# A change to a kernel

A Trainium2 kernel in raw Bass. Each change is traced through the code before it is run; then its result is given, and at the end why.

## The inputs

The reference program's inputs, by name, type and shape:

~~~text
L0_attn_x: float32 [2, 2048, 256]
L0_attn_Wq: float32 [256, 256]
L0_attn_Wk: float32 [256, 256]
L0_attn_Wv: float32 [256, 256]
L0_attn_Wu: float32 [256, 256]
L0_attn_Wo: float32 [256, 256]
L0_ffn_W_r: float32 [256, 256]
L0_ffn_W_k: float32 [256, 256]
L0_ffn_W_v: float32 [256, 256]
L0_ffn_mu_r: float32 [256]
L0_ffn_mu_k: float32 [256]
~~~

## The kernel

This version passes the check below. Parts that the changes do not touch are left out, as marked.

~~~python
from contextlib import ExitStack
import concourse.bass as bass
from concourse import mybir
F32 = mybir.dt.float32
F32R = mybir.dt.float32r
I32 = mybir.dt.int32
ALU = mybir.AluOpType
ACT = mybir.ActivationFunctionType
AX_X = mybir.AxisListType.X
P = 128
D = 256
HALVES = D // P
HEAD = 16
TILES = 4
BLOCK = TILES * P
ROW = TILES * D
BANK = 512
LN_EPS = 1e-5
NORM_EPS = 1e-12
RSQRT_MAGIC = 0x5F3759DF
NEWTON_STEPS = 3
WEIGHTS = ("ffn_k", "ffn_r", "ffn_v", "k", "v", "u", "q")
PHASE1_FFN = ("ffn_r", "ffn_v")
PLAIN = ("ffn_r", "ffn_v", "o")
def macaron(nc, x, w_t, mu_r, mu_k, out):
    tokens = x.shape[0]
    batches, seq = 2, tokens // 2
    NB = tokens // BLOCK
    BB = seq // BLOCK
    assert x.shape[1] == D and seq % BLOCK == 0 and NB == batches * BB
    with ExitStack() as ctx:
        def sb(name, shape, dt=F32):
            return ctx.enter_context(nc.sbuf_tensor(name, shape, dt))
        def sem(name):
            return ctx.enter_context(nc.semaphore(name))
        xs = sb("xs", [P, NB * ROW])
# ... lines 37 to 58 left out
        kv_bd = sb("kv_bd", [P, NB * D])
# ... lines 60 to 62 left out
        mix = sb("mix", [P, 2, HALVES, BLOCK])
        mix_k_hi = sb("mix_k_hi", [P, HALVES, BLOCK], F32R)
        mix_k_lo = sb("mix_k_lo", [P, HALVES, BLOCK], F32R)
        act_k = sb("act_k", [P, HALVES, BLOCK])
# ... lines 67 to 78 left out
        with ExitStack() as phase1_memory:
            def sb1(name, shape):
                return phase1_memory.enter_context(nc.sbuf_tensor(name, shape, F32R))
# ... lines 82 to 92 left out
        mix_hi, mix_lo = (mix_k_hi, mix_r_hi), (mix_k_lo, mix_r_lo)
        w_parts = {name: (*w_both, slice(n * D, (n + 1) * D)) for n, name in enumerate(split_both)}
        w_parts |= {name: (*w_ffn1, slice(n * D, (n + 1) * D)) for n, name in enumerate(PHASE1_FFN)}
        ps01 = ctx.enter_context(nc.psum_tensor("ps01", [P, 2, BANK], F32))
        ps23 = ctx.enter_context(nc.psum_tensor("ps23", [P, 2, BANK], F32))
        ps45 = ctx.enter_context(nc.psum_tensor("ps45", [P, 2, BANK], F32))
        ps67 = ctx.enter_context(nc.psum_tensor("ps67", [P, 2, BANK], F32))
# ... lines 100 to 117 left out
        s_mix_hi = [sem(f"s_{rk}hi") for rk in "kr"]
        s_mix_lo = [sem(f"s_{rk}lo") for rk in "kr"]
        s_k = sem("s_k")
        s_r = sem("s_r")
        s_relu_k = sem("s_relu_k")
        s_act_k = sem("s_act_k")
        s_act_hi = sem("s_act_hi")
        s_act_lo = sem("s_act_lo")
        s_gate = sem("s_gate")
        s_f = sem("s_f")
# ... lines 128 to 137 left out
        s_relu_q = sem("s_relu_q")
# ... lines 139 to 142 left out
        s_kv_bd = sem("s_kv_bd")
# ... lines 144 to 150 left out
        s_gout = sem("s_gout")
        s_gt = sem("s_gt")
        s_g = sem("s_g")
        s_wo = sem("s_wo")
        s_x2 = sem("s_x2")
        s_x3 = sem("s_x3")
        s_out = sem("s_out")
        NEWTON_OPS = 3 + 3 * NEWTON_STEPS - 1
        def row(tile, block, start=0, n=ROW):
            return tile[:, bass.ds(block * ROW + start, n)]
        block = ctx.enter_context(nc.Block())
        def load_weights(eng, which):
            for n in which:
                eng.dma_start(w_raw[:, n, :, :], w_t[WEIGHTS[n]].rearrange("(c p) e -> p c e", p=P)
                              ).then_inc(s_w_in[n], 16)
        @block.sync
        def _(sp):
            def load_x(b):
                if b > 0:
                    sp.wait_ge(s_x_in, b * 16)
                sp.dma_start(row(xs, b).rearrange("p (t d) -> p t d", t=TILES),
                             x[bass.ds(b * BLOCK, BLOCK), :].rearrange("(t p) d -> p t d", p=P)
                             ).then_inc(s_x_in, 16)
            def load_q(j):
                sp.wait_ge(s_relu_q, (j + 1) * HALVES)
                if j > 0:
                    sp.wait_ge(s_o, j * 2)
                sp.dma_start(q_blk[:], row(q_store, j)).then_inc(s_q_back, 16)
            def load_plain(name):
                sp.dma_start(w_plain[name], w_t[name].rearrange("(c p) e -> p c e", p=P)).then_inc(s_plain, 16)
            def store_x(b):
                sp.wait_ge(s_x3, (b + 1) * 2)
                sp.dma_start(out[bass.ds(b * BLOCK, BLOCK), :].rearrange("(t p) d -> p t d", p=P),
                             row(xs, b).rearrange("p (t d) -> p t d", t=TILES)).then_inc(s_out, 16)
            load_x(0)
            load_weights(sp, range(2, len(WEIGHTS)))
            for b in range(1, NB):
                load_x(b)
            load_q(0)
            sp.wait_ge(s_f, 2 * NB)
            for name in PLAIN:
                load_plain(name)
            for j in range(1, 3):
                load_q(j)
            for j in range(3, NB):
                load_q(j)
                store_x(j - 3)
            for b in range(NB - 3, NB):
                store_x(b)
            sp.wait_ge(s_out, 16 * NB)
        @block.gpsimd
        def _(pool):
# ... lines 203 to 205 left out
            nc.gpsimd.memset(zeros[:], 0.0).then_inc(s_const, 1)
            pool.wait_ge(s_const, 4)
            nc.gpsimd.affine_select(out=ident[:], in_=ident[:], compare_op=ALU.not_equal, fill=1.0, base=0,
                                    pattern=[[-1, P]], channel_multiplier=1).then_inc(s_const, 1)
            by_head = head_mask[:].rearrange("p (h e) -> p h e", e=HEAD)
            nc.gpsimd.affine_select(out=by_head, in_=by_head, compare_op=ALU.is_ge, fill=0.0, base=0,
                                    pattern=[[-HEAD, P // HEAD], [0, HEAD]],
                                    channel_multiplier=1).then_inc(s_const, 1)
            pool.wait_ge(s_const, 6)
            nc.gpsimd.affine_select(out=by_head, in_=by_head, compare_op=ALU.is_ge, fill=0.0, base=HEAD - 1,
                                    pattern=[[HEAD, P // HEAD], [0, HEAD]],
                                    channel_multiplier=-1).then_inc(s_const, 1)
            def ln_scales(kind, n, first=False):
                pool.wait_ge(s_mv[kind], (n + 1) * TILES)
                nc.gpsimd.tensor_tensor(neg_mean[kind][:], zeros[:], meanvar[kind][:, :, 0],
                                        ALU.subtract).then_inc(s_pool[kind], 1)
                nc.gpsimd.tensor_scalar(var_eps[kind][:], meanvar[kind][:, :, 1], 1.0, LN_EPS,
                                        ALU.mult, ALU.add).then_inc(s_pool[kind], 1)
                pool.wait_ge(s_pool[kind], (n + 1) * 2)
                if not first:
                    pool.wait_ge(s_xn[kind], n * TILES)
                nc.gpsimd.tensor_tensor(rstd[kind][:], var_eps[kind][:], minus_half[:],
                                        ALU.pow).then_inc(s_ln[kind], 1)
                pool.wait_ge(s_ln[kind], n * 2 + 1)
                nc.gpsimd.tensor_tensor(shift[kind][:], neg_mean[kind][:], rstd[kind][:],
                                        ALU.mult).then_inc(s_ln[kind], 1)
            def mix_low(rk, f, first=False):
                for h in range(HALVES):
                    pool.wait_ge(s_mix_hi[rk], f * 2 + h + 1)
                    if not first and h == 0:
                        pool.wait_ge((s_k, s_r)[rk], f * 2)
                    nc.gpsimd.tensor_tensor(mix_lo[rk][:, h, :], mix[:, rk, h, :],
                                            mix_hi[rk][:, h, :].bitcast(F32),
                                            ALU.subtract).then_inc(s_mix_lo[rk], 1)
            def square_k(f):
                for h in range(HALVES):
                    pool.wait_ge(s_act_hi, f * 2 + h + 1)
                    nc.gpsimd.tensor_tensor(act_k[:, h, :], act_k[:, h, :], act_k[:, h, :],
                                            ALU.mult).then_inc(s_act_k, 1)
            def act_low(f, first=False):
                for h in range(HALVES):
                    pool.wait_ge(s_act_k, f * 2 + h + 1)
                    if not first and h == 0:
                        pool.wait_ge(s_f, f * 2)
                    nc.gpsimd.tensor_tensor(act_lo[:, h, :], act_k[:, h, :],
                                            act_hi[:, h, :].bitcast(F32), ALU.subtract).then_inc(s_act_lo, 1)
            def scale_gate(j, first=False):
                pool.wait_ge(s_rn, j + 1)
                if not first:
                    pool.wait_ge(s_gout, j * 2)
                nc.gpsimd.tensor_tensor(scale_u[:].rearrange("p (n e) -> p n e", e=HEAD),
                                        row(silu_u, j).rearrange("p (n e) -> p n e", e=HEAD),
                                        head_rn[:].unsqueeze(2).to_broadcast([P, heads, HEAD]),
                                        ALU.mult).then_inc(s_scale_u, 1)
            def add_ffn2(f):
                b = f - NB
                for n in range(2):
                    pool.wait_ge(s_gated, f * 2 + n + 1)
                    xb = row(xs, b, n * BANK, BANK)
                    nc.gpsimd.tensor_tensor(xb, xb, gate[:, n, :], ALU.add).then_inc(s_x3, 1)
            ln_scales("A", 0, first=True)
            mix_low(0, 0, first=True)
            ln_scales("A", 1)
            mix_low(1, 0, first=True)
            square_k(0)
            act_low(0, first=True)
            mix_low(0, 1)
            ln_scales("B", 0, first=True)
            mix_low(1, 1)
            with pool.Fori(1, NB - 1) as i:
                square_k(i)
                ln_scales("A", i + 1)
                act_low(i)
                mix_low(0, i + 1)
                ln_scales("B", i)
                mix_low(1, i + 1)
            square_k(NB - 1)
            act_low(NB - 1)
            ln_scales("B", NB - 1)
            scale_gate(0, first=True)
            ln_scales("A", NB)
            scale_gate(1)
            mix_low(0, NB)
            with pool.Fori(2, NB) as j:
                scale_gate(j)
                ln_scales("A", j + (NB - 1))
                add_ffn2(j + (NB - 2))
                mix_low(0, j + (NB - 1))
            ln_scales("A", 2 * NB - 1)
            add_ffn2(2 * NB - 2)
            mix_low(0, 2 * NB - 1)
            add_ffn2(2 * NB - 1)
        @block.scalar
        def _(act):
            load_weights(act, range(2))
            act.dma_start(mu[:, 0, :], mu_k).then_inc(s_mu_in, 16)
            act.dma_start(mu[:, 1, :], mu_r).then_inc(s_mu_in, 16)
            def split_weights(lo, hi):
                for n in range(lo, hi):
                    act.wait_ge(s_w_in[n], 16)
                    w_hi, _, cols = w_parts[WEIGHTS[n]]
                    nc.scalar.activation(w_hi[:, :, cols], w_raw[:, n, :, :], ACT.Identity,
                                         scale=0.5 if WEIGHTS[n] == "ffn_v" else 1.0).then_inc(s_w_hi, 1)
            def normalize(kind, n, b, first=False):
                act.wait_ge(s_ln[kind], (n + 1) * 2)
                if not first:
                    act.wait_ge(s_t[kind], n * HALVES)
                for t in range(TILES):
                    nc.scalar.activation(xn[kind][:, t, :], row(xs, b, t * D, D), ACT.Identity,
                                         bias=shift[kind][:, t:t + 1],
                                         scale=rstd[kind][:, t:t + 1]).then_inc(s_xn[kind], 1)
            def previous(f, rk, h):
                act.wait_ge(s_xt, f * 2 + h + 1)
                nc.scalar.activation(mix[:, rk, h, :], xt[:, h, 0:BLOCK], ACT.Copy,
                                     scale=one_mu[:, rk, h:h + 1]).then_inc(s_prev, 1)
            def previous_k(f, first=False):
                if first:
                    act.wait_ge(s_keep, 4)
                else:
                    act.wait_ge(s_mix, f * 4)
                    nc.scalar.activation(xt[:, :, 0:1], xt[:, :, BLOCK:BLOCK + 1], ACT.Copy,
                                         scale=keep[:, bass.ds(f, 1)]).then_inc(s_halo, 1)
                    act.wait_ge(s_halo, f * 1)
                    act.wait_ge(s_mix_lo[0], f * 2)
                for h in range(HALVES):
                    act.wait_ge(s_t["A"], f * 2 + h + 1)
                    nc.scalar.activation(xt[:, h, 1:1 + BLOCK], ps23[:, h, :], ACT.Identity).then_inc(s_xt, 1)
                    previous(f, 0, h)
            def previous_r(f, s_used=None):
                if s_used is not None:
                    act.wait_ge(s_used, f * 2)
                for h in range(HALVES):
                    previous(f, 1, h)
            def mix_high(f, rk, first=False):
                if not first:
                    act.wait_ge((s_k, s_r)[rk], f * 2)
                for h in range(HALVES):
                    act.wait_ge(s_mix, f * 4 + rk * 2 + h + 1)
                    nc.scalar.activation(mix_hi[rk][:, h, :], mix[:, rk, h, :],
                                         ACT.Identity).then_inc(s_mix_hi[rk], 1)
            def relu_k(f, h):
                act.wait_ge(s_k, f * 2 + h + 1)
                nc.scalar.activation(act_k[:, h, :], ps23[:, h, :], ACT.Relu).then_inc(s_relu_k, 1)
            def square_high(f, h):
                act.wait_ge(s_relu_k, f * 2 + h + 1)
                nc.scalar.activation(act_hi[:, h, :], act_k[:, h, :], ACT.Square).then_inc(s_act_hi, 1)
            def activate_k(f, first=False):
                if not first:
                    act.wait_ge(s_act_lo, f * 2)
                relu_k(f, 0)
                if not first:
                    act.wait_ge(s_f, f * 2)
                square_high(f, 0)
                relu_k(f, 1)
                square_high(f, 1)
            def activate_k_plain(f):
                act.wait_ge(s_f, f * 2)
                for h in range(HALVES):
                    relu_k(f, h)
                    act.wait_ge(s_relu_k, f * 2 + h + 1)
                    nc.scalar.activation(act_k[:, h, :], act_k[:, h, :], ACT.Square).then_inc(s_act_k, 1)
            def sigmoid_r(f, s_added=None, added=0):
                for n in range(2):
                    act.wait_ge(s_r, f * 2 + n + 1)
                    if s_added is not None and n == 0:
                        act.wait_ge(s_added, added)
                    nc.scalar.activation(gate[:, n, :], ps45[:, n, :], ACT.Sigmoid).then_inc(s_gate, 1)
            def x2_high(a, ps=ps01, first=False):
                for h in range(HALVES):
                    act.wait_ge(s_t["B"], a * 2 + h + 1)
                    if not first and h == 0:
                        act.wait_ge(s_q, a * 2)
                    nc.scalar.activation(x2_hi[:, h, :], ps[:, h, :], ACT.Identity).then_inc(s_x2_hi, 1)
            def sigmoid_u(a, first=False):
                for n in range(2):
                    act.wait_ge(s_u, a * 2 + n + 1)
                    if first and n == 0:
                        act.wait_ge(s_w_lo, len(WEIGHTS))
                    nc.scalar.activation(row(silu_u, a, n * BANK, BANK), ps01[:, n, :], ACT.Sigmoid).then_inc(s_sig_u, 1)
            def relu_q(a):
                for h in range(HALVES):
                    act.wait_ge(s_q, a * 2 + h + 1)
                    nc.scalar.activation(row(q_store, a, h * BLOCK, BLOCK), ps67[:, h, :],
                                         ACT.Relu).then_inc(s_relu_q, 1)
            def square_heads(j, ps=ps67, first=False):
                for n in range(2):
                    act.wait_ge(s_o, j * 2 + n + 1)
                    if not first and n == 0:
                        act.wait_ge(s_ss, j * 2)
                    nc.scalar.activation(squares[:, n, :], ps[:, n, :], ACT.Square,
                                         scale=float(HEAD) ** -0.5).then_inc(s_sq, 1)
            def copy_g(j, ps=ps67, first=False):
                for h in range(HALVES):
                    act.wait_ge(s_gt, j * 2 + h + 1)
                    if not first and h == 0:
                        act.wait_ge(s_wo, j * 2)
                    nc.scalar.activation(g_t[:, h, :], ps[:, h, :], ACT.Identity).then_inc(s_g, 1)
            split_weights(0, 2)
            normalize("A", 0, 0, first=True)
            previous_k(0, first=True)
            previous_r(0)
            mix_high(0, 0, first=True)
            mix_high(0, 1, first=True)
            normalize("A", 1, 1)
            split_weights(2, 3)
            activate_k(0, first=True)
            sigmoid_r(0)
            previous_k(1)
            previous_r(1, s_mix_lo[1])
            mix_high(1, 0)
            mix_high(1, 1)
            split_weights(3, len(WEIGHTS))
            def phase1(i, first=False):
                normalize("B", i - 1, i - 1, first=first)
                activate_k(i)
                x2_high(i - 1, first=first)
                sigmoid_r(i, s_x1, i * 2)
                normalize("A", i + 1, i + 1)
                previous_k(i + 1)
                previous_r(i + 1, s_mix_lo[1])
                mix_high(i + 1, 0)
                sigmoid_u(i - 1, first=first)
                mix_high(i + 1, 1)
                relu_q(i - 1)
            phase1(1, first=True)
            with act.Fori(2, NB - 1) as i:
                phase1(i)
            normalize("B", NB - 2, NB - 2)
            activate_k(NB - 1)
            x2_high(NB - 2)
            sigmoid_r(NB - 1, s_x1, 2 * (NB - 1))
            square_heads(0, ps23, first=True)
            sigmoid_u(NB - 2)
            relu_q(NB - 2)
            normalize("B", NB - 1, NB - 1)
            x2_high(NB - 1, ps45)
            copy_g(0, ps23, first=True)
            sigmoid_u(NB - 1)
            square_heads(1, ps23)
            relu_q(NB - 1)
            normalize("A", NB, 0)
            copy_g(1)
            previous_k(NB)
            mix_high(NB, 0)
            square_heads(2)
            previous_r(NB, s_r)
            def phase2(j, s_added, added, last=False):
                activate_k_plain(j + (NB - 2))
                sigmoid_r(j + (NB - 2), s_added, added)
                normalize("A", j + (NB - 1), j - 1)
                copy_g(j)
                previous_k(j + (NB - 1))
                mix_high(j + (NB - 1), 0)
                if not last:
                    square_heads(j + 1)
                previous_r(j + (NB - 1), s_r)
            phase2(2, s_x1, 2 * NB)
            with act.Fori(3, NB - 1) as j:
                phase2(j, s_x3, (j - 2) * 2)
            phase2(NB - 1, s_x3, 2 * (NB - 3), last=True)
            activate_k_plain(2 * NB - 2)
# ... lines 467 to 474 left out
        def _(dve):
            nc.vector.memset(keep[:], 1.0).then_inc(s_keep, 1)
            nc.vector.memset(xt[:, :, 0:1], 0.0).then_inc(s_keep, 1)
            dve.wait_ge(s_keep, 2)
            nc.vector.memset(keep[:, 0:2 * NB:BB], 0.0).then_inc(s_keep, 1)
            dve.wait_ge(s_mu_in, 32)
            nc.vector.tensor_scalar(one_mu[:], mu[:], -1.0, 1.0, ALU.mult, ALU.add).then_inc(s_keep, 1)
            def split_weights(lo, hi):
                for n in range(lo, hi):
                    dve.wait_ge(s_w_hi, n + 1)
                    w_hi, w_lo, cols = w_parts[WEIGHTS[n]]
                    nc.vector.scalar_tensor_tensor(
                        out=w_lo[:, :, cols], in0=w_raw[:, n, :, :],
                        scalar=0.5 if WEIGHTS[n] == "ffn_v" else 1.0,
                        in1=w_hi[:, :, cols].bitcast(F32), op0=ALU.mult, op1=ALU.subtract).then_inc(s_w_lo, 1)
            def ln_stats(kind, n, b, first=False):
                col = 2 * "AB".index(kind)
                if not first:
                    dve.wait_ge(s_mv[kind], n * TILES)
                nc.vector.memset(wait_here[:, col:col + 1], 0.0)
                for t in range(TILES):
                    nc.vector.bn_stats(stats[kind][:, t, :], row(xs, b, t * D, D)).then_inc(s_bn[kind], 1)
                if not first:
                    dve.wait_ge(s_ln[kind], n * 2)
                dve.wait_ge(s_bn[kind], (n + 1) * TILES)
                nc.vector.memset(wait_here[:, col + 1:col + 2], 0.0)
                for t in range(TILES):
                    nc.vector.bn_aggr(meanvar[kind][:, t, :], stats[kind][:, t, :]).then_inc(s_mv[kind], 1)
            def mix_current(rk, f):
                for h in range(HALVES):
                    dve.wait_ge(s_prev, f * 4 + rk * 2 + h + 1)
                    m = mix[:, rk, h, :]
                    nc.vector.scalar_tensor_tensor(out=m, in0=xt[:, h, 1:1 + BLOCK], scalar=mu[:, rk, h:h + 1],
                                                   in1=m, op0=ALU.mult, op1=ALU.add).then_inc(s_mix, 1)
            def gate_ffn(f, half=False):
                for n in range(2):
                    dve.wait_ge(s_f, f * 2 + n + 1)
                    dve.wait_ge(s_gate, f * 2 + n + 1)
                    if half:
                        gated = nc.vector.scalar_tensor_tensor(out=gate[:, n, :], in0=ps45[:, n, :], scalar=0.5,
                                                               in1=gate[:, n, :], op0=ALU.mult, op1=ALU.mult)
                    else:
                        gated = nc.vector.tensor_tensor(gate[:, n, :], ps45[:, n, :], gate[:, n, :], ALU.mult)
                    gated.then_inc(s_gated, 1)
            def add_ffn1(f):
                for n in range(2):
                    dve.wait_ge(s_gated, f * 2 + n + 1)
                    xb = row(xs, f, n * BANK, BANK)
                    nc.vector.tensor_tensor(xb, xb, gate[:, n, :], ALU.add).then_inc(s_x1, 1)
            def x2_low(a, ps=ps01):
                for h in range(HALVES):
                    dve.wait_ge(s_x2_hi, a * 2 + h + 1)
                    nc.vector.tensor_tensor(x2_lo[:, h, :], ps[:, h, :], x2_hi[:, h, :].bitcast(F32),
                                            ALU.subtract).then_inc(s_x2_lo, 1)
            def keep_kv(a, first=False):
                for t in range(TILES):
                    dve.wait_ge(s_kv, a * TILES + t + 1)
                    if not first and t == 0:
                        dve.wait_ge(s_kvs, a * 1)
                    nc.vector.tensor_copy(v_tok[:, t, :], ps67[:, t % 2, D:2 * D]).then_inc(s_kv_tok, 1)
                    nc.vector.tensor_scalar(k_tok[:, t, :], ps67[:, t % 2, 0:D], 0.0, None,
                                            ALU.max).then_inc(s_kv_tok, 1)
            def silu(a, n):
                dve.wait_ge(s_sig_u, a * 2 + n + 1)
                su = row(silu_u, a, n * BANK, BANK)
                nc.vector.tensor_tensor(su, ps01[:, n, :], su, ALU.mult).then_inc(s_silu, 1)
            def keep_kv_part(a):
                dve.wait_ge(s_kvs, a + 1)
                nc.vector.tensor_copy(kv_part[:, bass.ds(a * D, D)], ps01[:, 0, 0:D]).then_inc(s_kv_part, 1)
            def sum_kv(batch):
                first = batch * BB
                part = [kv_part[:, (first + n) * D:(first + n + 1) * D] for n in range(BB)]
                dve.wait_ge(s_kv_part, first + BB)
                for n in range(1, BB):
                    if n > 1:
                        dve.wait_ge(s_sum, batch * (BB - 1) + n - 1)
                    nc.vector.tensor_tensor(part[0], part[0], part[n], ALU.add).then_inc(s_sum, 1)
            def diagonal_kv(batch, dst):
                return nc.vector.tensor_tensor(
                    dst.rearrange("p (h e) -> p h e", h=HALVES),
                    kv_part[:, batch * BB * D:(batch * BB + 1) * D].rearrange("p (h e) -> p h e", h=HALVES),
                    head_mask[:].unsqueeze(1).to_broadcast([P, HALVES, P]), ALU.mult)
            def keep_kv_of_first():
                dve.wait_ge(s_sum, BB - 1)
                dve.wait_ge(s_const, 7)
                diagonal_kv(0, kv_first[:]).then_inc(s_kv_first, 1)
            def place_kv(batch):
                dve.wait_ge(s_sum, (batch + 1) * (BB - 1))
                if batch == 0:
                    dve.wait_ge(s_t["B"], 2 * NB)
                    dve.wait_ge(s_kvs, NB)
                for n in range(BB):
                    first = (batch * BB + n) * D
                    diagonal_kv(batch, kv_bd[:, first:first + D]).then_inc(s_kv_bd, 1)
            def add_attention(j, n, ps=ps01):
                dve.wait_ge(s_wo, j * 2 + n + 1)
                xb = row(xs, j, n * BANK, BANK)
                nc.vector.tensor_tensor(xb, xb, ps[:, n, :], ALU.add).then_inc(s_x2, 1)
            def head_norms(j, attention_of=None, mix_of=None, first=False):
                for n in range(2):
                    dve.wait_ge(s_sq, j * 2 + n + 1)
                    nc.vector.tensor_reduce(head_ss[:, n * heads // 2:(n + 1) * heads // 2],
                                            squares[:, n, :].rearrange("p (g e) -> p g e", e=HEAD),
                                            AX_X, ALU.add).then_inc(s_ss, 1)
                if mix_of is not None:
                    mix_current(1, mix_of)
                dve.wait_ge(s_ss, (j + 1) * 2)
                step = [0]
                def then(ins, meanwhile=None):
                    step[0] += 1
                    ins.then_inc(s_newton, 1)
                    if meanwhile is not None:
                        meanwhile()
                    dve.wait_ge(s_newton, j * NEWTON_OPS + step[0])
                then(nc.vector.tensor_scalar(head_ss[:], head_ss[:], NORM_EPS ** 2, None, ALU.max))
                then(nc.vector.tensor_scalar(head_half, head_ss[:].bitcast(I32), 1, None,
                                             ALU.arith_shift_right))
                then(nc.vector.tensor_scalar(head_y[:].bitcast(I32), head_half, -1.0, float(RSQRT_MAGIC),
                                             ALU.mult, ALU.add))
                if not first:
                    dve.wait_ge(s_scale_u, j * 1)
                for n in range(NEWTON_STEPS):
                    last = n == NEWTON_STEPS - 1
                    then(nc.vector.tensor_tensor(head_t[:], head_y[:], head_y[:], ALU.mult))
                    then(nc.vector.scalar_tensor_tensor(out=head_t[:], in0=head_t[:], scalar=-0.5,
                                                        in1=head_ss[:], op0=ALU.mult, op1=ALU.mult))
                    y = nc.vector.scalar_tensor_tensor(out=head_rn[:] if last else head_y[:], in0=head_t[:],
                                                       scalar=1.5, in1=head_y[:], op0=ALU.add, op1=ALU.mult)
                    if last:
                        y.then_inc(s_rn, 1)
                    elif not first and attention_of is not None:
                        then(y, lambda: add_attention(attention_of, n))
                    else:
                        then(y)
                assert step[0] == NEWTON_OPS
            def gate_heads(j, ps=ps67, first=False):
                dve.wait_ge(s_scale_u, j + 1)
                if not first:
                    dve.wait_ge(s_gt, j * 2)
                for n in range(2):
                    nc.vector.tensor_tensor(gout[:, 2 * n:2 * n + 2, :],
                                            ps[:, n, :].rearrange("p (t d) -> p t d", t=2),
                                            scale_u[:, n * BANK:(n + 1) * BANK].rearrange("p (t d) -> p t d", t=2),
                                            ALU.mult).then_inc(s_gout, 1)
            def stats_of_input(f, first=False):
                dve.wait_ge(s_x_in, (f + 1) * 16)
                ln_stats("A", f, f, first=first)
            def stats_of_x1(a, first=False):
                dve.wait_ge(s_x1, (a + 1) * 2)
                ln_stats("B", a, a, first=first)
            def stats_of_x2(f, b):
                dve.wait_ge(s_x2, (b + 1) * 2)
                ln_stats("A", f, b)
            stats_of_input(0, first=True)
            split_weights(0, 2)
            stats_of_input(1)
            mix_current(0, 0)
            mix_current(1, 0)
            split_weights(2, 3)
            mix_current(0, 1)
            gate_ffn(0)
            add_ffn1(0)
            mix_current(1, 1)
            stats_of_x1(0, first=True)
            split_weights(3, len(WEIGHTS))
            def phase1(i, first=False):
                stats_of_input(i + 1)
                x2_low(i - 1)
                keep_kv(i - 1, first=first)
                mix_current(0, i + 1)
                gate_ffn(i)
                add_ffn1(i)
                silu(i - 1, 0)
                stats_of_x1(i)
                silu(i - 1, 1)
                mix_current(1, i + 1)
                keep_kv_part(i - 1)
            phase1(1, first=True)
            with dve.Fori(2, NB - 1) as i:
                phase1(i)
            sum_kv(0)
            keep_kv_of_first()
# ... lines 657 to 664 left out
            keep_kv_part(NB - 2)
            x2_low(NB - 1, ps45)
            gate_heads(0, ps23, first=True)
            keep_kv(NB - 1)
            silu(NB - 1, 0)
            silu(NB - 1, 1)
            add_attention(0, 0, ps45)
            add_attention(0, 1, ps45)
            stats_of_x2(NB, 0)
            head_norms(1)
            keep_kv_part(NB - 1)
            gate_heads(1, ps23)
            place_kv(0)
            sum_kv(1)
            place_kv(1)
            mix_current(0, NB)
            with dve.Fori(2, NB) as j:
                head_norms(j, attention_of=j - 1, mix_of=j + (NB - 2))
                stats_of_x2(j + (NB - 1), j - 1)
                gate_heads(j)
                gate_ffn(j + (NB - 2), half=True)
                mix_current(0, j + (NB - 1))
            mix_current(1, 2 * NB - 2)
            for n in range(2):
                add_attention(NB - 1, n)
            stats_of_x2(2 * NB - 1, NB - 1)
            gate_ffn(2 * NB - 2, half=True)
            mix_current(0, 2 * NB - 1)
            mix_current(1, 2 * NB - 1)
            gate_ffn(2 * NB - 1, half=True)
        @block.tensor
        def _(pe):
            def product(dst, a_hi, a_lo, b_hi, b_lo, start, stop):
                nc.tensor.matmul(dst, a_hi, b_hi, start=start, stop=False)
                nc.tensor.matmul(dst, a_hi, b_lo, start=False, stop=False)
                return nc.tensor.matmul(dst, a_lo, b_hi, start=False, stop=stop)
            def weight(name, c, start=0, n=D):
                w_hi, w_lo, cols = w_parts[name]
                cols = slice(cols.start + start, cols.start + start + n)
                return w_hi[:, c, cols], w_lo[:, c, cols]
            def token_rows(hi, lo, c, t):
                cols = slice(t * P, (t + 1) * P)
                return hi[:, c, cols], lo[:, c, cols]
            def to_features(kind, n, ps):
                for h in range(HALVES):
                    for t in range(TILES):
                        if h == 0:
                            pe.wait_ge(s_xn[kind], n * TILES + t + 1)
                        last = nc.tensor.transpose(ps[:, h, t * P:(t + 1) * P],
                                                   xn[kind][:, t, h * P:(h + 1) * P], ident[:])
                    last.then_inc(s_t[kind], 1)
            def transpose_a(f, first=False):
                if not first:
                    pe.wait_ge(s_relu_k, f * 2)
                to_features("A", f, ps23)
            def ffn_k(f):
                for m in range(HALVES):
                    for c in range(HALVES):
                        if m == 0:
                            pe.wait_ge(s_mix_hi[0], f * 2 + c + 1)
                            pe.wait_ge(s_mix_lo[0], f * 2 + c + 1)
                        last = product(ps23[:, m, :], *weight("ffn_k", c, m * P, P),
                                       mix_hi[0][:, c, :], mix_lo[0][:, c, :], c == 0, c == HALVES - 1)
                    last.then_inc(s_k, 1)
# ... lines 729 to 747 left out
            def ffn_r_plain(f):
                pe.wait_ge(s_mix, f * 4 + 4)
                pe.wait_ge(s_gated, f * 2)
                by_tiles_plain(ps45, mix[:, 1, :, :], "ffn_r", s_r)
            def ffn_v_plain(f):
                pe.wait_ge(s_act_k, f * 2 + 2)
                by_tiles_plain(ps45, act_k, "ffn_v", s_f, s_gate, f * 2 + 1)
            def ffn_r(f, first=False, tiles=range(TILES)):
                if 0 in tiles:
                    pe.wait_ge(s_mix_hi[1], f * 2 + 2)
                    pe.wait_ge(s_mix_lo[1], f * 2 + 2)
                    if not first:
                        pe.wait_ge(s_gated, f * 2)
                by_tiles(ps45, mix_hi[1], mix_lo[1], "ffn_r", s_r, tiles=tiles)
            def ffn_v(f):
                pe.wait_ge(s_act_hi, f * 2 + 2)
                pe.wait_ge(s_act_lo, f * 2 + 2)
                by_tiles(ps45, act_hi, act_lo, "ffn_v", s_f, s_gate, f * 2 + 1)
            def wait_ps01(a):
                pe.wait_ge(s_kv_part, a * 1)
                pe.wait_ge(s_silu, a * 2)
            def transpose_b(a, first=False):
                if not first:
                    wait_ps01(a)
                to_features("B", a, ps01)
# ... lines 773 to 784 left out
            def u_of_tokens(a):
                by_tiles(ps01, x2_hi, x2_lo, "u", s_u)
            def q_of_tokens(a):
                pe.wait_ge(s_kv_tok, a * 8 + 8)
                for m in range(HALVES):
                    for c in range(HALVES):
                        last = product(ps67[:, m, :], *weight("q", c, m * P, P),
                                       x2_hi[:, c, :], x2_lo[:, c, :], c == 0, c == HALVES - 1)
                    last.then_inc(s_q, 1)
            def sum_kv_of_block(a):
                pe.wait_ge(s_kv_tok, a * 8 + 8)
                pe.wait_ge(s_silu, a * 2 + 1)
                for h in range(HALVES):
                    half = slice(h * P, (h + 1) * P)
                    for t in range(TILES):
                        last = nc.tensor.matmul(ps01[:, 0, half], k_tok[:, t, half], v_tok[:, t, half],
                                                start=(t == 0), stop=(t == TILES - 1))
                last.then_inc(s_kvs, 1)
            def attend(j, ps, kv, at):
                pe.wait_ge(s_q_back, (j + 1) * 16)
                for t in range(TILES):
                    for h in range(HALVES):
                        last = nc.tensor.matmul(
                            ps[:, t // 2, (t % 2) * D + h * P:(t % 2) * D + (h + 1) * P],
                            q_blk[:, h * BLOCK + t * P:h * BLOCK + (t + 1) * P],
                            kv[:, bass.ds(at + h * P, P)], start=True, stop=True)
                    if t % 2:
                        last.then_inc(s_o, 1)
            def transpose_g(j, ps=ps67):
                pe.wait_ge(s_gout, j * 2 + 2)
                for h in range(HALVES):
                    for t in range(TILES):
                        last = nc.tensor.transpose(ps[:, h, t * P:(t + 1) * P],
                                                   gout[:, t, h * P:(h + 1) * P], ident[:])
                    last.then_inc(s_gt, 1)
            def project_out(j, ps=ps01):
                pe.wait_ge(s_g, j * 2 + 2)
                by_tiles_plain(ps, g_t, "o", s_wo)
            pe.wait_ge(s_const, 7)
# ... lines 824 to 830 left out
            def phase1(i, first=False):
                ffn_k(i)
                ffn_r(i, tiles=(0, 1))
                transpose_b(i - 1, first=first)
                ffn_r(i, tiles=(2, 3))
                if first:
                    pe.wait_ge(s_w_lo, len(WEIGHTS))
                kv_of_tokens(i - 1, first=first)
                transpose_a(i + 1)
                ffn_v(i)
                u_of_tokens(i - 1)
                q_of_tokens(i - 1)
                sum_kv_of_block(i - 1)
# ... lines 844 to 852 left out
            pe.wait_ge(s_kv_first, 1)
            pe.wait_ge(s_relu_k, 2 * NB)
            attend(0, ps23, kv_first, 0)
            u_of_tokens(NB - 2)
# ... lines 857 to 863 left out
            u_of_tokens(NB - 1)
            pe.wait_ge(s_plain, 16 * len(PLAIN))
            project_out(0, ps45)
            attend(1, ps23, kv_first, 0)
            q_of_tokens(NB - 1)
            sum_kv_of_block(NB - 1)
            pe.wait_ge(s_relu_q, 2 * NB)
            transpose_g(1)
            transpose_a(NB)
            wait_ps01(NB)
            pe.wait_ge(s_kv_bd, NB)
            with pe.Fori(2, NB) as j:
                pe.wait_ge(s_g, j * 2)
                attend(j, ps67, kv_bd, j * D)
                pe.wait_ge(s_x2, (j - 1) * 2)
                project_out(j - 1)
                ffn_k(j + (NB - 2))
                ffn_r_plain(j + (NB - 2))
                ffn_v_plain(j + (NB - 2))
                transpose_g(j)
                transpose_a(j + (NB - 1))
            pe.wait_ge(s_x2, (NB - 1) * 2)
            project_out(NB - 1)
            ffn_k(2 * NB - 2)
            ffn_r_plain(2 * NB - 2)
            ffn_v_plain(2 * NB - 2)
            transpose_a(2 * NB - 1)
            ffn_k(2 * NB - 1)
            ffn_r_plain(2 * NB - 1)
            ffn_v_plain(2 * NB - 1)
_W = {"ffn_k": "L0_ffn_W_k", "ffn_r": "L0_ffn_W_r", "ffn_v": "L0_ffn_W_v", "k": "L0_attn_Wk",
      "v": "L0_attn_Wv", "u": "L0_attn_Wu", "q": "L0_attn_Wq", "o": "L0_attn_Wo"}
def kernel(**inputs):
# ... lines 897 to 906 left out
    def dram(name):
        return nc.dram_tensor(name, arrays[name].shape, F32, kind="ExternalInput").ap()
    out = nc.dram_tensor("out_dram", arrays["x_dram"].shape, F32, kind="ExternalOutput").ap()
# ... lines 910 to 914 left out
~~~

## The check

Each version is built for the chip and then run in the instruction-level simulator with its race detector on. The run must end, and the outputs must be finite and agree with the reference within bounds. A version can fail by a data race, a semaphore race, a deadlock, NaN or inf, wrong values, a read of memory that it has not written, or a refusal by the build. The simulator fills memory that was never written with NaN and refuses most reads of bytes that still belong to an earlier tile.

## Change 1, to the kernel above

~~~diff
--- before.py
+++ after.py
@@ -229,14 +229,14 @@
                 pool.wait_ge(s_ln[kind], n * 2 + 1)
                 nc.gpsimd.tensor_tensor(shift[kind][:], neg_mean[kind][:], rstd[kind][:],
                                         ALU.mult).then_inc(s_ln[kind], 1)
-            def mix_low(rk, f, first=False):
-                for h in range(HALVES):
-                    pool.wait_ge(s_mix_hi[rk], f * 2 + h + 1)
+            def k_low(f, first=False):
+                for h in range(HALVES):
+                    pool.wait_ge(s_mix_hi[0], f * 2 + h + 1)
                     if not first and h == 0:
-                        pool.wait_ge((s_k, s_r)[rk], f * 2)
-                    nc.gpsimd.tensor_tensor(mix_lo[rk][:, h, :], mix[:, rk, h, :],
-                                            mix_hi[rk][:, h, :].bitcast(F32),
-                                            ALU.subtract).then_inc(s_mix_lo[rk], 1)
+                        pool.wait_ge(s_k, f * 2)
+                    nc.gpsimd.tensor_tensor(mix_lo[0][:, h, :], mix[:, 0, h, :],
+                                            mix_hi[0][:, h, :].bitcast(F32),
+                                            ALU.subtract).then_inc(s_mix_lo[0], 1)
             def square_k(f):
                 for h in range(HALVES):
                     pool.wait_ge(s_act_hi, f * 2 + h + 1)
@@ -264,36 +264,33 @@
                     xb = row(xs, b, n * BANK, BANK)
                     nc.gpsimd.tensor_tensor(xb, xb, gate[:, n, :], ALU.add).then_inc(s_x3, 1)
             ln_scales("A", 0, first=True)
-            mix_low(0, 0, first=True)
+            k_low(0, first=True)
             ln_scales("A", 1)
-            mix_low(1, 0, first=True)
             square_k(0)
             act_low(0, first=True)
-            mix_low(0, 1)
+            k_low(1)
             ln_scales("B", 0, first=True)
-            mix_low(1, 1)
             with pool.Fori(1, NB - 1) as i:
                 square_k(i)
                 ln_scales("A", i + 1)
                 act_low(i)
-                mix_low(0, i + 1)
+                k_low(i + 1)
                 ln_scales("B", i)
-                mix_low(1, i + 1)
             square_k(NB - 1)
             act_low(NB - 1)
             ln_scales("B", NB - 1)
             scale_gate(0, first=True)
             ln_scales("A", NB)
             scale_gate(1)
-            mix_low(0, NB)
             with pool.Fori(2, NB) as j:
+                k_low(j + (NB - 2))
                 scale_gate(j)
                 ln_scales("A", j + (NB - 1))
                 add_ffn2(j + (NB - 2))
-                mix_low(0, j + (NB - 1))
+            k_low(2 * NB - 2)
             ln_scales("A", 2 * NB - 1)
             add_ffn2(2 * NB - 2)
-            mix_low(0, 2 * NB - 1)
+            k_low(2 * NB - 1)
             add_ffn2(2 * NB - 1)
         @block.scalar
         def _(act):
@@ -343,25 +340,20 @@
                     act.wait_ge(s_mix, f * 4 + rk * 2 + h + 1)
                     nc.scalar.activation(mix_hi[rk][:, h, :], mix[:, rk, h, :],
                                          ACT.Identity).then_inc(s_mix_hi[rk], 1)
-            def relu_k(f, h):
+            def relu_k(f, h, s_relu_used=None, s_high_used=None):
                 act.wait_ge(s_k, f * 2 + h + 1)
+                if s_relu_used is not None:
+                    act.wait_ge(s_relu_used, f * 2)
                 nc.scalar.activation(act_k[:, h, :], ps23[:, h, :], ACT.Relu).then_inc(s_relu_k, 1)
-            def square_high(f, h):
                 act.wait_ge(s_relu_k, f * 2 + h + 1)
+                if s_high_used is not None:
+                    act.wait_ge(s_high_used, f * 2)
                 nc.scalar.activation(act_hi[:, h, :], act_k[:, h, :], ACT.Square).then_inc(s_act_hi, 1)
-            def activate_k(f, first=False):
-                if not first:
-                    act.wait_ge(s_act_lo, f * 2)
-                relu_k(f, 0)
-                if not first:
-                    act.wait_ge(s_f, f * 2)
-                square_high(f, 0)
-                relu_k(f, 1)
-                square_high(f, 1)
             def activate_k_plain(f):
                 act.wait_ge(s_f, f * 2)
                 for h in range(HALVES):
-                    relu_k(f, h)
+                    act.wait_ge(s_k, f * 2 + h + 1)
+                    nc.scalar.activation(act_k[:, h, :], ps23[:, h, :], ACT.Relu).then_inc(s_relu_k, 1)
                     act.wait_ge(s_relu_k, f * 2 + h + 1)
                     nc.scalar.activation(act_k[:, h, :], act_k[:, h, :], ACT.Square).then_inc(s_act_k, 1)
             def sigmoid_r(f, s_added=None, added=0):
@@ -394,7 +386,7 @@
                         act.wait_ge(s_ss, j * 2)
                     nc.scalar.activation(squares[:, n, :], ps[:, n, :], ACT.Square,
                                          scale=float(HEAD) ** -0.5).then_inc(s_sq, 1)
-            def copy_g(j, ps=ps67, first=False):
+            def copy_g(j, ps=ps01, first=False):
                 for h in range(HALVES):
                     act.wait_ge(s_gt, j * 2 + h + 1)
                     if not first and h == 0:
@@ -408,17 +400,19 @@
             mix_high(0, 1, first=True)
             normalize("A", 1, 1)
             split_weights(2, 3)
-            activate_k(0, first=True)
+            relu_k(0, 0)
+            relu_k(0, 1)
             sigmoid_r(0)
             previous_k(1)
             previous_r(1, s_mix_lo[1])
             mix_high(1, 0)
             mix_high(1, 1)
             split_weights(3, len(WEIGHTS))
+            normalize("B", 0, 0, first=True)
             def phase1(i, first=False):
-                normalize("B", i - 1, i - 1, first=first)
-                activate_k(i)
+                relu_k(i, 0, s_act_lo, s_f)
                 x2_high(i - 1, first=first)
+                relu_k(i, 1)
                 sigmoid_r(i, s_x1, i * 2)
                 normalize("A", i + 1, i + 1)
                 previous_k(i + 1)
@@ -426,13 +420,14 @@
                 mix_high(i + 1, 0)
                 sigmoid_u(i - 1, first=first)
                 mix_high(i + 1, 1)
+                normalize("B", i, i)
                 relu_q(i - 1)
             phase1(1, first=True)
             with act.Fori(2, NB - 1) as i:
                 phase1(i)
-            normalize("B", NB - 2, NB - 2)
-            activate_k(NB - 1)
+            relu_k(NB - 1, 0, s_act_lo, s_f)
             x2_high(NB - 2)
+            relu_k(NB - 1, 1)
             sigmoid_r(NB - 1, s_x1, 2 * (NB - 1))
             square_heads(0, ps23, first=True)
             sigmoid_u(NB - 2)
@@ -453,11 +448,11 @@
                 activate_k_plain(j + (NB - 2))
                 sigmoid_r(j + (NB - 2), s_added, added)
                 normalize("A", j + (NB - 1), j - 1)
+                if not last:
+                    square_heads(j + 1)
                 copy_g(j)
                 previous_k(j + (NB - 1))
                 mix_high(j + (NB - 1), 0)
-                if not last:
-                    square_heads(j + 1)
                 previous_r(j + (NB - 1), s_r)
             phase2(2, s_x1, 2 * NB)
             with act.Fori(3, NB - 1) as j:
@@ -506,6 +501,14 @@
                     m = mix[:, rk, h, :]
                     nc.vector.scalar_tensor_tensor(out=m, in0=xt[:, h, 1:1 + BLOCK], scalar=mu[:, rk, h:h + 1],
                                                    in1=m, op0=ALU.mult, op1=ALU.add).then_inc(s_mix, 1)
+            def r_low(f, first=False):
+                if not first:
+                    dve.wait_ge(s_r, f * 2)
+                for h in range(HALVES):
+                    dve.wait_ge(s_mix_hi[1], f * 2 + h + 1)
+                    nc.vector.tensor_tensor(mix_lo[1][:, h, :], mix[:, 1, h, :],
+                                            mix_hi[1][:, h, :].bitcast(F32),
+                                            ALU.subtract).then_inc(s_mix_lo[1], 1)
             def gate_ffn(f, half=False):
                 for n in range(2):
                     dve.wait_ge(s_f, f * 2 + n + 1)
@@ -566,25 +569,24 @@
                 for n in range(BB):
                     first = (batch * BB + n) * D
                     diagonal_kv(batch, kv_bd[:, first:first + D]).then_inc(s_kv_bd, 1)
-            def add_attention(j, n, ps=ps01):
-                dve.wait_ge(s_wo, j * 2 + n + 1)
-                xb = row(xs, j, n * BANK, BANK)
-                nc.vector.tensor_tensor(xb, xb, ps[:, n, :], ALU.add).then_inc(s_x2, 1)
-            def head_norms(j, attention_of=None, mix_of=None, first=False):
+            def add_attention(j, ps=ps01):
+                for n in range(2):
+                    dve.wait_ge(s_wo, j * 2 + n + 1)
+                    xb = row(xs, j, n * BANK, BANK)
+                    nc.vector.tensor_tensor(xb, xb, ps[:, n, :], ALU.add).then_inc(s_x2, 1)
+            def head_norms(j, mix_of=None, first=False):
                 for n in range(2):
                     dve.wait_ge(s_sq, j * 2 + n + 1)
                     nc.vector.tensor_reduce(head_ss[:, n * heads // 2:(n + 1) * heads // 2],
                                             squares[:, n, :].rearrange("p (g e) -> p g e", e=HEAD),
                                             AX_X, ALU.add).then_inc(s_ss, 1)
                 if mix_of is not None:
-                    mix_current(1, mix_of)
+                    mix_current(0, mix_of)
                 dve.wait_ge(s_ss, (j + 1) * 2)
                 step = [0]
-                def then(ins, meanwhile=None):
+                def then(ins):
                     step[0] += 1
                     ins.then_inc(s_newton, 1)
-                    if meanwhile is not None:
-                        meanwhile()
                     dve.wait_ge(s_newton, j * NEWTON_OPS + step[0])
                 then(nc.vector.tensor_scalar(head_ss[:], head_ss[:], NORM_EPS ** 2, None, ALU.max))
                 then(nc.vector.tensor_scalar(head_half, head_ss[:].bitcast(I32), 1, None,
@@ -602,8 +604,6 @@
                                                        scalar=1.5, in1=head_y[:], op0=ALU.add, op1=ALU.mult)
                     if last:
                         y.then_inc(s_rn, 1)
-                    elif not first and attention_of is not None:
-                        then(y, lambda: add_attention(attention_of, n))
                     else:
                         then(y)
                 assert step[0] == NEWTON_OPS
@@ -630,12 +630,14 @@
             stats_of_input(1)
             mix_current(0, 0)
             mix_current(1, 0)
+            r_low(0, first=True)
             split_weights(2, 3)
             mix_current(0, 1)
             gate_ffn(0)
             add_ffn1(0)
+            stats_of_x1(0, first=True)
             mix_current(1, 1)
-            stats_of_x1(0, first=True)
+            r_low(1)
             split_weights(3, len(WEIGHTS))
             def phase1(i, first=False):
                 stats_of_input(i + 1)
@@ -646,8 +648,9 @@
                 add_ffn1(i)
                 silu(i - 1, 0)
                 stats_of_x1(i)
+                mix_current(1, i + 1)
                 silu(i - 1, 1)
-                mix_current(1, i + 1)
+                r_low(i + 1)
                 keep_kv_part(i - 1)
             phase1(1, first=True)
             with dve.Fori(2, NB - 1) as i:
@@ -668,8 +671,7 @@
             keep_kv(NB - 1)
             silu(NB - 1, 0)
             silu(NB - 1, 1)
-            add_attention(0, 0, ps45)
-            add_attention(0, 1, ps45)
+            add_attention(0, ps45)
             stats_of_x2(NB, 0)
             head_norms(1)
             keep_kv_part(NB - 1)
@@ -677,16 +679,16 @@
             place_kv(0)
             sum_kv(1)
             place_kv(1)
-            mix_current(0, NB)
             with dve.Fori(2, NB) as j:
-                head_norms(j, attention_of=j - 1, mix_of=j + (NB - 2))
+                head_norms(j, mix_of=j + (NB - 2))
+                mix_current(1, j + (NB - 2))
+                add_attention(j - 1)
                 stats_of_x2(j + (NB - 1), j - 1)
                 gate_heads(j)
                 gate_ffn(j + (NB - 2), half=True)
-                mix_current(0, j + (NB - 1))
+            mix_current(0, 2 * NB - 2)
             mix_current(1, 2 * NB - 2)
-            for n in range(2):
-                add_attention(NB - 1, n)
+            add_attention(NB - 1)
             stats_of_x2(2 * NB - 1, NB - 1)
             gate_ffn(2 * NB - 2, half=True)
             mix_current(0, 2 * NB - 1)
@@ -810,7 +812,7 @@
                             kv[:, bass.ds(at + h * P, P)], start=True, stop=True)
                     if t % 2:
                         last.then_inc(s_o, 1)
-            def transpose_g(j, ps=ps67):
+            def transpose_g(j, ps=ps01):
                 pe.wait_ge(s_gout, j * 2 + 2)
                 for h in range(HALVES):
                     for t in range(TILES):
@@ -867,23 +869,27 @@
             attend(1, ps23, kv_first, 0)
             q_of_tokens(NB - 1)
             sum_kv_of_block(NB - 1)
-            pe.wait_ge(s_relu_q, 2 * NB)
+            wait_ps01(NB)
             transpose_g(1)
             transpose_a(NB)
-            wait_ps01(NB)
             pe.wait_ge(s_kv_bd, NB)
-            with pe.Fori(2, NB) as j:
-                pe.wait_ge(s_g, j * 2)
-                attend(j, ps67, kv_bd, j * D)
-                pe.wait_ge(s_x2, (j - 1) * 2)
-                project_out(j - 1)
+            pe.wait_ge(s_relu_q, 2 * NB)
+            attend(2, ps67, kv_bd, 2 * D)
+            project_out(1)
+            def phase2(j, last=False):
                 ffn_k(j + (NB - 2))
                 ffn_r_plain(j + (NB - 2))
                 ffn_v_plain(j + (NB - 2))
+                if not last:
+                    pe.wait_ge(s_gout, (j + 1) * 2)
+                    attend(j + 1, ps67, kv_bd, (j + 1) * D)
+                pe.wait_ge(s_x2, j * 2)
                 transpose_g(j)
                 transpose_a(j + (NB - 1))
-            pe.wait_ge(s_x2, (NB - 1) * 2)
-            project_out(NB - 1)
+                project_out(j)
+            with pe.Fori(2, NB - 1) as j:
+                phase2(j)
+            phase2(NB - 1, last=True)
             ffn_k(2 * NB - 2)
             ffn_r_plain(2 * NB - 2)
             ffn_v_plain(2 * NB - 2)
~~~

### Trace

**Step 1. The diff, hunk by hunk.**
- Pool: `mix_low` becomes `k_low` for rk=0 only, on `mix_lo[0]`, with `s_mix_hi[0]`, `s_k` and `s_mix_lo[0]`. The rk=1 calls go. The second-phase call moves to the head of the loop body.
- ACT helpers: `activate_k`/`square_high` fold into `relu_k(f, h, s_relu_used, s_high_used)`, touching `act_k`, `act_hi` and ps23. In `activate_k_plain` the `relu_k` call is inlined. `copy_g` defaults to ps01.
- ACT phase 1: `x2_high(i - 1)` goes between the two halves of `relu_k`. `normalize("B", i, i)` moves one trip earlier.
- ACT phase 2: `square_heads(j + 1)` moves before `copy_g`, `previous_k` and `mix_high`.
- DVE: new `r_low` writes `mix_lo[1]`. `add_attention` does both halves. `head_norms` runs `mix_current(0, mix_of)`. `mix_current(0, NB)` before the loop is removed, and `mix_current(1, ...)` and `add_attention` follow `head_norms`.
- DVE phase 1: `stats_of_x1`, `mix_current(1, ..)`, `silu` and `r_low` are reordered.
- PE: `transpose_g` defaults to ps01. The prologue runs `attend(2, ps67, ...)` and `project_out(1)`. The loop body becomes `phase2(j)`, with its last trip outside.

**Step 2. `relu_k` and its removed waits.**
The old code waited `s_act_lo >= f*2` before the first Relu and `s_f >= f*2` before the first Square. Does the second half lose either? `relu_k(i, 0, s_act_lo, s_f)` waits on both, for both halves of the previous trip, and `relu_k(i, 1)` comes later in the same ACT stream. At i=1 the values are `s_act_lo >= 2` and `s_f >= 2`. The Square of each half still waits `s_relu_k >= f*2 + h + 1`. The cover is complete.

**Step 3. `x2_high(i - 1)` between the halves.**
Could it block `relu_k(i, 1)` for ever? It waits `s_t["B"] >= (i-1)*2 + h + 1`. PE issues `transpose_b(i - 1)` after `ffn_k(i)` and tiles 0 and 1 of `ffn_r(i)`, with no wait on the second Relu. `xn["B"]` for i-1 was written a trip earlier, or by the added `normalize("B", 0, 0, first=True)`. `transpose_a(i + 1)`, which waits `s_relu_k`, comes after `transpose_b`. No cycle here.

**Step 4. `normalize("B", i, i)` moved up.**
It waits `s_ln["B"] >= (i+1)*2`, from pool's `ln_scales("B", i)`, which stands after `k_low(i + 1)`. That needs `mix_high(i + 1, 0)`, earlier on ACT. The statistics need DVE's `stats_of_x1(i)`, after `silu(i - 1, 0)`, which needs `sigmoid_u(i - 1)`, also earlier on ACT. The overwrite of `xn["B"]` waits `s_t["B"] >= i*2`. Trips 1 to NB-2 do B for 1 to NB-2, so deleting `normalize("B", NB - 2, NB - 2)` after the loop leaves the count right.

**Step 5. `r_low`.**
`mix_lo[1]` is allocated F32R, and the operands are SBUF slices starting at partition 0, legal for VectorE. It waits `s_r >= f*2` before overwriting what `ffn_r` read, and `s_mix_hi[1] >= f*2 + h + 1` for its source. That wait implies the matching `s_mix`, so `mix` is complete. `previous_r(i + 1, s_mix_lo[1])` waits for `(i+1)*2`, met by `r_low(i)` of the earlier trip. In trip i, `r_low(i + 1)` needs `mix_high(i + 1, 1)`, which follows `sigmoid_u(i - 1)`. PE reaches `u_of_tokens(i - 1)` without needing `r_low(i + 1)`. This closes.

**Step 6. ps01 for `transpose_g(1)`.**
Old readers of ps01 are `silu` and `keep_kv_part`. PE now calls `wait_ps01(NB)`, i.e. `s_kv_part >= NB` and `s_silu >= 2*NB`, before `transpose_g(1)`. DVE reaches `keep_kv_part(NB - 1)` after `head_norms(1)`, which needs `square_heads(1, ps23)`, already ahead on ACT. `copy_g(1)` reads ps01 after `s_gt`, and `project_out(1)` waits `s_g >= 4` before overwriting. `attend(2, ps67, ...)` waits `s_relu_q >= 2*NB` first. These orders hold. The bodies of `by_tiles`, `by_tiles_plain` and `kv_of_tokens` are partly left out and are not relied on.

**Step 7. The removed `mix_current(0, NB)`.**
Who now supplies its `s_mix` increments, and before what? Count `s_mix`, two per `mix_current`. The calls for f=0 and 1 give 8, and `phase1(i)` for i=1..NB-2 gives four each, for f=2..NB-1. The total is 4*NB. With NB=8 that is 32. The index formulas of the kernel need exactly four per f, so the omitted DVE lines cannot hold a spare call for f=NB.

After `place_kv(1)`, DVE enters the loop with j=2 and calls `head_norms(2, mix_of=NB)`. Its first instruction there is behind `dve.wait_ge(s_sq, j * 2 + n + 1)`, that is `s_sq >= 5`. Only after both reductions does it reach `mix_current(0, mix_of)`.

**Step 8. Who raises `s_sq` to 5.**
`square_heads(0)` and `square_heads(1)` bring it to 4. The next is `square_heads(2)` in ACT's straight-line part, which no hunk edits. Its order is:
`copy_g(1)`, `previous_k(NB)`, `mix_high(NB, 0)`, `square_heads(2)`, `previous_r(NB, s_r)`.
The move of `square_heads` was made inside `phase2` only, for `square_heads(j + 1)` with j from 2, so heads 3 onwards.

**Step 9. What `mix_high(NB, 0)` needs.**
It waits `s_k >= 2*NB`, which phase 1 supplies, then `act.wait_ge(s_mix, f * 4 + rk * 2 + h + 1)` with f=NB, rk=0, h=0: `s_mix >= 4*NB + 1`, 33 for NB=8. The counter is at 32. The thirty-third increment comes from `mix_current(0, NB)`, which sits behind `s_sq >= 5` on DVE. `square_heads(2)` sits behind `mix_high(NB, 0)` on ACT. Each engine's stream stops at its wait, so neither advances.

Could another engine break it? Every `s_mix` increment is in `mix_current` on DVE, and every `s_sq` increment is in `square_heads` on ACT. There is no exit. In the old order DVE ran `mix_current(0, NB)` before the loop, which fed `mix_high` first.

**Step 10. The rest.**
Pool stops in `k_low(NB)` at `s_mix_hi[0] >= 2*NB + 1`. PE can finish `attend(2)` and `project_out(1)`, then stops in `ffn_k(NB)` on the same semaphore. SP waits for stores that depend on them. Inside the loop, later trips agree among themselves, since `square_heads(j + 1)` precedes `mix_high(j + (NB - 1), 0)`. Only the prologue kept the old order.

**Step 11. Weighing.**
No race was found in the accesses that run before the stop; the riskiest, ps01 reuse, is closed by `wait_ps01(NB)`. The ACT/DVE cycle does not depend on timing, so it is met on every schedule. The forecast is a hang at the start of the second phase, with ACT waiting on `s_mix` and DVE on `s_sq`.

Verdict before the run: it deadlocks (chance of passing: 3 in 100).

### Result

The version deadlocked.

~~~text
DeadlockException: Deadlock detected!
simulate(): machine quiescent with 8 timeline(s) still parked — deadlock:
  Core 0: ACT waits for DVE, DVE waits for ACT.
  The program has branches, so an instruction said to be still to come may never run.
  Core 0: ACT is stuck at I-782 (Activation, kernel.py:341): s_mix (Sem129) is 32 and must be >= 33. DVE I-1647 (TensorScalarPtr, kernel.py:502) would add 1, but comes 4 instructions after I-1635, where DVE is stuck; 11 more instructions would add to it.
  Core 0: DVE is stuck at I-1635 (TensorReduce, kernel.py:580): s_sq (Sem160) is 4 and must be >= 5. ACT I-787 (Activation, kernel.py:387) would add 1, but comes 3 instructions after I-782, where ACT is stuck; 5 more instructions would add to it.
  Core 0: PL is stuck at I-271 (EventSemaphore, just before kernel.py:237): s_khi (Sem130) is 16 and must be >= 17. ACT I-782 (Activation, kernel.py:341) would add 1, but ACT is stuck at it; 9 more instructions would add to it.
  Core 0: SP is stuck at I-88 (DMACopy, kernel.py:183): s_x3 (Sem170) is 0 and must be >= 2. PL I-313 (TensorTensor, kernel.py:265) would add 1, but comes 17 instructions after I-271, where PL is stuck; 5 more instructions would add to it.
  Core 0: PE is stuck at I-2683 (EventSemaphore, just before kernel.py:700): s_khi (Sem130) is 16 and must be >= 17. ACT I-782 (Activation, kernel.py:341) would add 1, but ACT is stuck at it; 9 more instructions would add to it.
~~~

## Trying a fix

Step 9 of the trace found it: ACT at kernel.py:341 needs s_mix 33 and has 32; DVE at kernel.py:580 needs s_sq 5 and has 4. The repair runs square_heads(2) before copy_g(1), the order that the change gave phase2, keeping the removed mix_current(0, NB) out.

~~~diff
--- before.py
+++ after.py
@@ -440,8 +440,8 @@
             relu_q(NB - 1)
             normalize("A", NB, 0)
+            square_heads(2)
             copy_g(1)
             previous_k(NB)
             mix_high(NB, 0)
-            square_heads(2)
             previous_r(NB, s_r)
             def phase2(j, s_added, added, last=False):
~~~

square_heads(2) needs only attend(2), which PE issues before project_out(1) and without copy_g(1), so s_sq reaches 6 and DVE can go on to mix_current(0, NB). All counts stay the same, and s_ss >= 4 still guards squares. The new risk is a fault in the second-phase loop or the partly unprinted ACT tail that the early stop hid; the printed waits show none, so a pass is likely. Chance of passing: 89 in 100.

The patched version passed the check.

The pass confirms that moving `square_heads(2)` ahead of `mix_high(NB, 0)` ends the cycle and that no fault lay hidden behind it in the simulator; it was not run on a chip. It is a cure that keeps the whole change. It gives up the overlap of `copy_g(1)` with `attend(2)`. By the code, the place just before `previous_k(NB)` would also do.

## Why change 1 failed

A wait cannot be met when its missing increment stands behind another wait that in turn needs this stream to go on. The rule comes from the code: each stream stops at an unmet wait. In the passing kernel, `mix_current(0, NB)` before the DVE loop protected the ACT order. A chip would hang too (not run); the Trainium skill's page on debugging hangs lists unsatisfiable semaphore waits among the causes.

The trace in hindsight. Steps 7 to 9 decided it and hold. The stops that step 10 gives for Pool and PE agree with the message.

Step 6's list of the old readers of ps01 is too short: `sigmoid_u`, `x2_high` and `x2_low` read it as well. `silu` waits for `s_sig_u`, so `wait_ps01(NB)` covers `sigmoid_u` too, and the verdict is not touched.

Step 7's inference that the left-out DVE lines hold no call for f=NB is settled by the count in the message, which also confirms NB = 8. Step 10's claim that PE finishes `attend(2)` and `project_out(1)` fits PE's stop in `ffn_k(NB)`. Its claim that later trips agree went beyond the failing run; the pass of the patched version, with those trips unedited, supports it in the simulator. Step 6 set aside left-out bodies and did not carry the finding.

To carry over. When a producing call moves from before a loop into its body behind a new wait, check the hand-written prologue of the other engine's stream as well as its loop body: ahead of the moved call, the first trip must not need something that the prologue issues only after consuming the moved call's result.
